# A change to a kernel

A Trainium2 kernel in raw Bass. Each change is traced through the code before it is run; then its result is given, and at the end why.

## The inputs

From the reference program:

~~~python
kernel_name = 'mk_conv_preact_d2_conv_nchw64_d5a6e7'
~~~

The reference program's inputs, by name, type and shape:

~~~text
x: float32 [8, 64, 256, 256]
L0_conv_w_LL: float32 [64, 64]
L0_conv_b_LL: float32 [64]
L0_conv_w_LH: float32 [64, 64]
L0_conv_b_LH: float32 [64]
L0_conv_w_HL: float32 [64, 64]
L0_conv_b_HL: float32 [64]
L0_conv_w_HH: float32 [64, 64]
L0_conv_b_HH: float32 [64]
L1_conv_weights1: float32 [64, 64, 32, 32]
L1_conv_weights2: float32 [64, 64, 32, 32]
~~~

## The kernel

This version passes the check below. Parts that the changes do not touch are left out, as marked.

~~~python
from contextlib import ExitStack
import concourse.bass as bass
# ... lines 3 to 8 stand in the diff
P = 128
B, C, H, W = 8, 64, 256, 256
MODES = 32
HP, WP = H // 2, W // 2
K2 = 2 * MODES
CHUNK = 8
CHUNKS = HP // CHUNK
PAIRS = CHUNKS // 2
GROUP = 4
GROUPS = HP // GROUP
GCOLS = GROUP * WP
QUADS = MODES // 4
EPS = 1e-5
HPITCH = P * W + 1024
OCT = C // 8
# ... lines 24 to 33 stand in the diff
        lo, hi = TABLE[name]
        t[rows, lo:hi] = a.reshape(a.shape[0], -1)
    part = np.arange(P)
    put("ident", np.eye(P))
    group = (part % C) // 2
    put("gavg", (group[:, None] == group[None, :]) / 4.0)
    put("half", 0.5 * np.eye(P))
    rows = np.concatenate([np.arange(MODES), H - MODES + np.arange(MODES)])
    space = np.arange(H)
    cosines = np.cos(np.pi * ((rows[:, None] * space[None, :]) % (2 * (H - 1))) / (H - 1))
    ends_space = np.where((space == 0) | (space == H - 1), 1.0, 2.0)
    ends_rows = np.where((rows == 0) | (rows == H - 1), 1.0, 2.0)
    forward = cosines * ends_space[None, :]
    inverse = cosines * ends_rows[:, None]
    even, odd = forward[:MODES, 0::2], forward[:MODES, 1::2]
# ... lines 49 to 57 stand in the diff
    put("power", np.full((P, 2), -0.5))
    return t.astype(np.float32)
def stage_one(nc, tab, x, mix_t, biases, x1_scr, spec_scr):
    with ExitStack() as ctx:
        def sb(name, shape):
            return ctx.enter_context(nc.sbuf_tensor(name, shape, F32))
        def sem(name):
            return ctx.enter_context(nc.semaphore(name))
        raw = [sb(f"raw{i}", [P, CHUNK, 2, WP]) for i in range(2)]
# ... lines 67 to 71 left out
        spec = sb("spec", [C, 2, MODES, MODES])
# ... lines 73 to 87 left out
        ps_mix = [ctx.enter_context(nc.psum_tensor(f"ps_mix{i}", [P, 512], F32)) for i in range(4)]
        ps_t = [ctx.enter_context(nc.psum_tensor(f"ps_t{i}", [P, 512], F32)) for i in range(2)]
        ps_aw = ctx.enter_context(nc.psum_tensor("ps_aw", [P, 512], F32))
# ... lines 91 to 116 left out
        spec_read = sem("spec_read")
        spec_ready = sem("spec_ready")
        spec_stored = sem("spec_stored")
# ... lines 120 to 122 left out
        block = ctx.enter_context(nc.Block())
        @block.sync
        def _(sp):
            for buf in range(2):
                sp.sem_inc(stored[buf], 16)
            for half in range(2):
                sp.dma_start(wraw[C * half:C * half + C], mix_t).then_inc(params_in, 16)
                sp.dma_start(braw[C * half:C * half + C], biases).then_inc(params_in, 16)
            def load(row, buf):
                sp.dma_start(raw[buf][:, :, :, :].rearrange("p r j w -> p (r j w)"), x[row, :, :].rearrange("a p m -> p (a m)")).then_inc(loaded[buf], 16)
            for buf in range(2):
                load(ds(buf, 1), buf)
            with sp.Fori(1, PAIRS) as k:
                for buf in range(2):
                    sp.wait_ge(low_done, 2 * k + buf - 1)
                    sp.wait_ge(high_done, 2 * k + buf - 1)
                    load(ds(2 * k + buf, 1), buf)
            def store(row, count, buf):
                sp.wait_ge(x1_ready, count)
                sp.dma_start(x1_scr[row, 0:P * W].rearrange("r (p w) -> p r w", w=W),
                             x1[buf][:, :, :, :].rearrange("p r j w -> p r (j w)")).then_inc(stored[buf], 16)
            with sp.Fori(0, PAIRS * (B - 1)) as k:
                for buf in range(2):
                    sp.wait_ge(low_done, 2 * k + CHUNKS + buf - 1)
                    sp.wait_ge(high_done, 2 * k + CHUNKS + buf - 1)
                    load(ds(2 * k + CHUNKS + buf, 1), buf)
                for buf in range(2):
                    store(ds((2 * k + buf) * CHUNK, CHUNK), 4 * k + 2 * buf + 2, buf)
            with sp.Fori(PAIRS * (B - 1), PAIRS * B) as k:
                for buf in range(2):
                    store(ds((2 * k + buf) * CHUNK, CHUNK), 4 * k + 2 * buf + 2, buf)
            for buf in range(2):
                sp.wait_ge(stored[buf], 16 * (PAIRS * B) + 16)
        @block.gpsimd
        def _(pool):
            def high(c, buf):
                v = raw[buf][:, :, :, :]
                for g in range(2):
                    out = lh[:, lh_cols(c, g, 1)].rearrange("p (r w) -> p r w", w=WP)
                    rows = slice(GROUP * g, GROUP * g + GROUP)
                    ins = pool.tensor_tensor(out, v[:, rows, 0, :], v[:, rows, 1, :], ALU.subtract)
                ins.then_inc(high_done, 1)
            def power(step):
                pool.wait_ge(var_ready, step)
                pool.tensor_tensor(rstd[:, :], var[:, :], tab("power"), ALU.pow).then_inc(pow_done, 1)
            pool.wait_ge(mats_ready, 1)
            with pool.Fori(0, PAIRS) as k:
                for buf in range(2):
                    pool.wait_ge(loaded[buf], 16 * k + 16)
                    high(2 * k + buf, buf)
            power(1)
            with pool.Fori(0, B - 1) as b:
                with pool.Fori(0, PAIRS) as k:
                    for buf in range(2):
                        pool.wait_ge(mixed, b * GROUPS + 4 * k + 2 * buf + 2)
                        pool.wait_ge(loaded[buf], (b * PAIRS + PAIRS + k) * 16 + 16)
                        high(2 * k + buf, buf)
                power(b + 2)
            power(B + 1)
        @block.vector
        def _(dve):
            links = [0]
            def link(ins):
                links[0] += 1
                ins.then_inc(chain, 1)
                dve.wait_ge(chain, links[0] if base[0] is None else base[0] + links[0])
            base = [None]
            for buf in range(2):
                dve.sem_inc(x1_stats[buf], 1)
            for half in range(2):
                dve.memset(st_x1[:, half, :], 1.0).then_inc(chain, 1)
# ... lines 194 to 199 left out
                    link(dve.scalar_tensor_tensor(mt[:, s, C * i:C * i + C], hi, tab("sign")[:, i:i + 1], lo,
                                                  ALU.mult, ALU.add))
# ... lines 202 to 206 left out
            dve.sem_inc(mats_ready, 1)
            PROLOGUE = links[0]
            def low(c, buf):
                v = raw[buf][:, :, :, :]
                for g in range(2):
                    out = lh[:, lh_cols(c, g, 0)].rearrange("p (r w) -> p r w", w=WP)
                    rows = slice(GROUP * g, GROUP * g + GROUP)
                    ins = dve.tensor_tensor(out, v[:, rows, 0, :], v[:, rows, 1, :], ALU.add)
                ins.then_inc(low_done, 1)
            def stats_x(c, n):
                dve.wait_ge(low_done, n)
                dve.wait_ge(high_done, n)
                for g in range(2):
                    for s in range(2):
                        ins = dve.bn_stats(st_x[:, s, ds(c * 12 + g * 6, 6)], lh[:, lh_cols(c, g, s)])
                ins.then_inc(x_stats, 1)
            def stats_x1(k, buf, count):
                dve.wait_ge(x1_ready, count)
                for g in range(2):
                    for s in range(2):
                        ins = dve.bn_stats(st_x1[:, s, ds(k * 24 + buf * 12 + g * 6, 6)],
                                           x1[buf][:, GROUP * g:GROUP * g + GROUP, s, :])
                ins.then_inc(x1_stats[buf], 1)
            STEPS = 10
# ... lines 231 to 234 left out
            def finalise(step, first):
                base[0], links[0] = (step - 1) * STEPS + first, 0
                dve.memset(sm[:, :, :], 0.0)
                for n, st in enumerate((st_x, st_x1)):
                    for s in range(2):
                        ins = dve.bn_aggr(agg[:, n, s, :], st[:, s, :].rearrange("p (g k) -> p g k", k=6))
# ... lines 241 to 247 left out
                dve.tensor_tensor(vec[:, 1, :], sm[:, 0, :], sm[:, 1, :], ALU.add).then_inc(vec_ready, 1)
                dve.wait_ge(group_sum, step)
                link(dve.tensor_copy(gst[:, :, :], ps_st[:, 0:4].rearrange("p (m n) -> p m n", m=2)))
                link(dve.tensor_tensor(sm[:, 0, :], gst[:, 0, :], gst[:, 0, :], ALU.mult))
                link(dve.tensor_tensor(sm[:, 1, :], gst[:, 1, :], tab("eps"), ALU.add))
                dve.tensor_tensor(var[:, :], sm[:, 1, :], sm[:, 0, :], ALU.subtract).then_inc(var_ready, 1)
                dve.wait_ge(pow_done, step)
                dve.tensor_tensor(rm[:, :], rstd[:, :], gst[:, 0, :], ALU.mult).then_inc(rm_ready, 1)
                for s in range(2):
                    ins = dve.scalar_tensor_tensor(wlh[:, s, :], mt[:, s, :], rstd[:, 0:1], tab("half"),
                                                   ALU.mult, ALU.add)
                ins.then_inc(wlh_ready, 1)
                dve.wait_ge(mean_mix, step)
                dve.tensor_tensor(bias[:, 0:1], bconst[:, 0:1], ps_st[:, 4:5], ALU.subtract).then_inc(bias_ready, 1)
                dve.wait_ge(rm_ready, step)
                link(dve.tensor_scalar(sm[:, 0, 0:1], rm[:, 1:2], float((2 * (H - 1)) * (2 * (W - 1))), None, ALU.mult))
                assert links[0] == STEPS
            def spectrum(b):
# ... lines 266 to 273 stand in the diff
                                  ALU.subtract).then_inc(spec_ready, 1)
            with dve.Fori(0, PAIRS) as k:
                for buf in range(2):
                    dve.wait_ge(loaded[buf], 16 * k + 16)
                    low(2 * k + buf, buf)
                    stats_x(2 * k + buf, 2 * k + buf + 1)
            stats_landed(CHUNKS, 0)
            finalise(1, PROLOGUE)
            with dve.Fori(0, B - 1) as b:
# ... lines 283 to 299 left out
        def _(pe):
            def mix(g, c, par, wait):
                wait()
                for s in range(2):
                    ins = pe.matmul(ps_mix[2 * par + s][:, :], wlh[:, s, :], lh[:, lh_cols(c, g, s)],
                                    start=True, stop=True)
                ins.then_inc(mixed, 1)
            def turn(buf, g, count, wait):
                pe.wait_ge(x1_ready, count)
                for pair in range(2):
                    wait(pair)
                    for r in range(2):
                        for s in range(2):
                            ins = pe.transpose(ps_t[pair][:, (2 * r + s) * P:(2 * r + s + 1) * P],
                                               x1[buf][:, GROUP * g + 2 * pair + r, s, :], tab("ident"))
                    ins.then_inc(turned, 1)
            def along_w(m, count):
                pe.wait_ge(x1t_ready, count)
                for pair in range(2):
                    for r in range(2):
                        col = (m * GROUP + 2 * pair + r) * MODES
                        for s in range(2):
                            ins = pe.matmul(ps_aw[:, col:col + MODES], x1t[pair][:, 2 * r + s, :],
                                            tab("dw")[:, s * MODES:(s + 1) * MODES],
                                            start=s == 0, stop=s == 1)
                ins.then_inc(w_done, 1)
            def moments(step):
# ... lines 327 to 343 stand in the diff
                        n = g0 + 4 * k + m
                        nx = m + 2
                        mix(nx % 2, 2 * k + nx // 2, nx % 2, lambda: pe.wait_ge(x1_ready, n + 1))
                        if m == 0:
                            pe.wait_ge(aw_ready, 8 * b + k + 8)
                        along_w(m, 2 * n + 2)
                        turn((m + 1) // 2 % 2, (m + 1) % 2, n + 2,
                             lambda pair: pe.wait_ge(x1t_ready, 2 * n + pair + 1))
                for m in range(4):
                    n = g0 + 4 * (PAIRS - 1) + m
                    nx = m + 2
                    if nx < 4:
# ... lines 356 to 361 stand in the diff
                             lambda pair: pe.wait_ge(x1t_ready, 2 * n + pair + 1))
                pe.wait_ge(aw_ready, 8 * b + 16)
                def along_h(q):
                    pe.wait_ge(awt_ready, 8 * b + 8 + q + 1)
                    for j in range(4):
                        l8 = 4 * (q % 2) + j
                        for i in range(2):
                            ins = pe.matmul(ps_mix[q // 2][0:C, l8 * K2:(l8 + 1) * K2],
                                            awt[q % 2][:, j, C * i:C * i + C],
                                            tab("dh")[:, K2 * i:K2 * i + K2], start=i == 0, stop=i == 1)
                    ins.then_inc(h_done, 1)
                for q in range(MODES // 4):
                    if q >= 2:
                        pe.wait_ge(awt_ready, 8 * b + 8 + q - 1)
                    for j in range(4):
                        l = 4 * q + j
# ... lines 378 to 387 stand in the diff
            act.sem_inc(awt_ready, 8)
            act.sem_inc(spec_read, 4)
            def take(par, buf, g, count, wait):
                act.wait_ge(mixed, count)
                wait()
                for s in range(2):
                    ins = act.activation(x1[buf][:, GROUP * g:GROUP * g + GROUP, s, :],
                                         ps_mix[2 * par + s][:, :].rearrange("p (r w) -> p r w", w=WP),
                                         ACT.Identity, bias=bias[:, s:s + 1])
                ins.then_inc(x1_ready, 1)
            def take_turned(count, done):
                for pair in range(2):
                    act.wait_ge(turned, 2 * count - 1 + pair)
                    if pair == 0:
                        act.wait_ge(w_done, done)
                    act.activation(x1t[pair][:, :, :].rearrange("p a q -> p (a q)"), ps_t[pair][:, :],
                                   ACT.Copy).then_inc(x1t_ready, 1)
# ... lines 405 to 407 left out
            act.sem_inc(w_done, 1)
            act.sem_inc(spec_stored, 32)
            with act.Fori(0, B) as b:
# ... lines 411 to 415 left out
                with act.Fori(0, PAIRS - 1) as k:
                    for m in range(4):
# ... lines 418 to 426 left out
                        if m == 3:
                            act.wait_ge(w_done, n + 2)
                            act.activation(aw[:, ds(k * 512, 512)], ps_aw[:, :], ACT.Copy).then_inc(aw_ready, 1)
# ... lines 430 to 440 left out
                act.activation(aw[:, (PAIRS - 1) * 512:PAIRS * 512], ps_aw[:, :], ACT.Copy).then_inc(aw_ready, 1)
                for q in range(MODES // 4):
                    act.wait_ge(aw_turned, 8 * b + q + 1)
                    if q >= 2:
                        act.wait_ge(h_done, 8 * b + q - 1)
                    act.activation(awt[q % 2][:, :, :].rearrange("p a q -> p (a q)"), ps_t[q % 2][:, :],
                                   ACT.Copy).then_inc(awt_ready, 1)
# ... lines 448 to 454 stand in the diff
        def sb(name, shape):
# ... lines 456 to 467 stand in the diff
        dve_read = sem("f_dve_read")
        f_stored = [sem(f"f_stored{i}") for i in range(2)]
        block = ctx.enter_context(nc.Block())
# ... lines 471 to 554 stand in the diff
        added = sem("added")
        even_done = sem("even_done")
        odd_done = sem("odd_done")
        out_stored = [sem(f"out_stored{i}") for i in range(4)]
        block = ctx.enter_context(nc.Block())
        STEPS = B * OCT
        TURNS = STEPS // 2
        @block.sync
        def _(sp):
            for buf in range(4):
                sp.sem_inc(out_stored[buf], 16)
            def load(rows, octet, buf):
                cols = ds((buf % 2 * C + 8 * octet) * W, 8 * W)
                sp.dma_start(xt[buf][:, :, :].rearrange("p o w -> p (o w)"), x1_scr[rows, cols])\
                  .then_inc(x1_in[buf], 16)
            def store(turn, buf):
                sp.wait_ge(even_done, 4 * turn + buf + 1)
                sp.wait_ge(odd_done, 4 * turn + buf + 1)
                sp.dma_start(out[ds(4 * turn + buf, 1), :, :].rearrange("a p m -> p (a m)"),
                             ot[buf][:, :, :, :].rearrange("p o j w -> p (o j w)")).then_inc(out_stored[buf], 16)
            PER = OCT // 2
            for buf in range(4):
                load(ds(0, HP), buf // 2, buf)
            with sp.Fori(0, B - 1) as b:
                with sp.Fori(0, PER - 1) as t:
                    for buf in range(4):
                        store(b * PER + t, buf)
                        load(ds(b * HP, HP), 2 * t + 2 + buf // 2, buf)
                for buf in range(4):
                    store(b * PER + PER - 1, buf)
                    load(ds(b * HP + HP, HP), buf // 2, buf)
            with sp.Fori(0, PER - 1) as t:
                for buf in range(4):
                    store((B - 1) * PER + t, buf)
                    load(ds((B - 1) * HP, HP), 2 * t + 2 + buf // 2, buf)
            for buf in range(4):
                store(B * PER - 1, buf)
            for buf in range(4):
                sp.wait_ge(out_stored[buf], 16 * TURNS + 16)
        @block.tensor
        def _(pe):
            def along_w(step, par):
# ... lines 597 to 684 stand in the diff
    f_scr = nc.dram_tensor("f_scr", (B, MODES, K2, C), F32, kind="Internal").ap()
    with nc.sbuf_tensor("table", [P, TABLE_COLS], F32) as table:
        def tab(name):
            lo, hi = TABLE[name]
            return table[:, lo:hi]
        with nc.semaphore("table_in") as table_in, nc.Block() as block:
            @block.sync
            def _(sp):
                sp.dma_start(table[:, :], constants).then_inc(table_in, 16)
                sp.wait_ge(table_in, 16)
        stage_one(nc, tab, x, mix_t, biases, x1_scr, spec_scr)
        stage_two(nc, weights, spec_scr, f_scr)
        stage_three(nc, tab, x1_scr, f_scr, out)
def kernel(x, L0_conv_w_LL, L0_conv_b_LL, L0_conv_w_LH, L0_conv_b_LH, L0_conv_w_HL, L0_conv_b_HL,
           L0_conv_w_HH, L0_conv_b_HH, L1_conv_weights1, L1_conv_weights2):
    import concourse.bacc as bacc
    from concourse.bass_utils import run_bass_kernel_spmd
    a = np.asarray
    xs = a(x).reshape(B, C, CHUNKS, CHUNK, 2, WP, 2).transpose(0, 2, 4, 1, 3, 6, 5)
# ... lines 704 to 715 stand in the diff
    args = [nc.dram_tensor(name, v.shape, F32, kind="ExternalInput").ap() for name, v in arrays.items()]
    out = nc.dram_tensor("out", (B * OCT * 2, P, 8 * W), F32, kind="ExternalOutput").ap()
    build(nc, *args, out)
    got = run_bass_kernel_spmd(nc, [arrays], core_ids=[0]).results[0]["out"]
    got = got.reshape(B, OCT, 2, HP, 8, 2, WP).transpose(0, 1, 4, 3, 2, 6, 5)
    return np.ascontiguousarray(got).reshape(B, C, H, W)
~~~

## The check

Each version is built for the chip and then run in the instruction-level simulator with its race detector on. The run must end, and the outputs must be finite and agree with the reference within bounds. A version can fail by a data race, a semaphore race, a deadlock, NaN or inf, wrong values, a read of memory that it has not written, or a refusal by the build. The simulator fills memory that was never written with NaN and refuses most reads of bytes that still belong to an earlier tile.

## Change 1, to the kernel above

~~~diff
--- before.py
+++ after.py
@@ -3,6 +3,7 @@
 from concourse import mybir
 import numpy as np
 F32 = mybir.dt.float32
+F32R = mybir.dt.float32r
 ALU = mybir.AluOpType
 ACT = mybir.ActivationFunctionType
 ds = bass.ds
@@ -24,10 +25,14 @@
 TABLE = {}
 _at = 0
 for _name, _width in (("ident", P), ("gavg", P), ("half", P), ("dw", 2 * MODES), ("dh", 2 * K2),
-                      ("ch", 2 * HP), ("cw", 2 * WP), ("sign", 2), ("eps", 2), ("power", 2)):
+                      ("ch", 4 * HP), ("cw", 4 * WP), ("sign", 2), ("eps", 2), ("power", 2)):
     TABLE[_name] = (_at, _at + _width)
     _at += _width
 TABLE_COLS = _at
+def split(a):
+    a = a.astype(np.float32)
+    top = ((a.view(np.uint32) + np.uint32(0x800)) & np.uint32(0xFFFFF000)).view(np.float32)
+    return top, a - top
 def table_of_constants():
     t = np.zeros((P, TABLE_COLS), np.float64)
     def put(name, a, rows=slice(0, P)):
@@ -49,9 +54,10 @@
     put("dw", np.stack([even + odd, even - odd]).transpose(2, 0, 1))
     put("dh", np.stack([forward[:, 0::2], forward[:, 1::2]]).transpose(2, 0, 1))
     ch = np.stack([inverse[:, 0::2], inverse[:, 1::2]], axis=1)
-    put("ch", np.concatenate([ch, ch]))
+    put("ch", np.tile(np.stack(split(ch), axis=1), (2, 1, 1, 1)))
     even, odd = inverse[:MODES, 0::2], inverse[:MODES, 1::2]
-    put("cw", np.stack([(even + odd) / 2, (even - odd) / 2], axis=1), slice(0, MODES))
+    cw = np.stack([(even + odd) / 2, (even - odd) / 2], axis=1)
+    put("cw", np.tile(np.stack(split(cw), axis=1), (2, 1, 1, 1)), slice(0, 2 * MODES))
     upper = np.where(part < C, 1.0, -1.0)
     put("sign", np.stack([upper, -upper], axis=1))
     put("eps", np.tile([[4 * EPS, EPS]], (P, 1)))
@@ -266,8 +272,8 @@
                 dve.wait_ge(spec_stored, 32 * b + 32)
                 for q in range(4):
                     dve.wait_ge(h_done, 8 * b + 2 * q + 2)
-                    out = spec[:, :, :, 8 * q:8 * q + 8].rearrange("o h k l -> o l (h k)")
-                    dve.tensor_scalar(out, ps_mix[q][0:C, :].rearrange("o (l k) -> o l k", l=8),
+                    out = spec[:, :, 8 * q:8 * q + 8, :].rearrange("o h l k -> o l h k")
+                    dve.tensor_scalar(out, ps_mix[q][0:C, :].rearrange("o (l h k) -> o l h k", l=8, h=2),
                                       rstd[0:C, 1:2], None, ALU.mult).then_inc(spec_read, 1)
                 dve.wait_ge(spec_read, 4 * b + 8)
                 dve.tensor_scalar(spec[:, 0, 0, 0:1], spec[:, 0, 0, 0:1], sm[0:C, 0, 0:1], None,
@@ -327,17 +333,19 @@
                 pe.wait_ge(vec_ready, step)
                 pe.matmul(ps_st[:, 0:4], tab("gavg"), vec[:, :, :].rearrange("p m n -> p (m n)"),
                           start=True, stop=True).then_inc(group_sum, 1)
+            def mix_mean(step):
                 pe.wait_ge(rm_ready, step)
                 pe.matmul(ps_st[:, 4:5], mt[:, 0, :], rm[:, 0:1], start=True, stop=True).then_inc(mean_mix, 1)
             pe.wait_ge(mats_ready, 1)
             moments(1)
+            mix_mean(1)
             with pe.Fori(0, B) as b:
                 g0 = b * GROUPS
                 def start_mix():
                     pe.wait_ge(wlh_ready, b + 1)
-                    pe.wait_ge(spec_read, 4 * b + 4)
+                    pe.wait_ge(spec_read, 4 * b + 2)
                 mix(0, 0, 0, start_mix)
-                mix(1, 0, 1, lambda: None)
+                mix(1, 0, 1, lambda: pe.wait_ge(spec_read, 4 * b + 4))
                 turn(0, 0, g0 + 1, lambda pair: pe.wait_ge(awt_ready, 8 * b + 8))
                 with pe.Fori(0, PAIRS - 1) as k:
                     for m in range(4):
@@ -356,6 +364,8 @@
                         mix(nx % 2, 2 * (PAIRS - 1) + nx // 2, nx % 2, lambda: pe.wait_ge(x1_ready, n + 1))
                     if m == 0:
                         pe.wait_ge(aw_ready, 8 * b + PAIRS - 1 + 8)
+                    if m == 3:
+                        moments(b + 2)
                     along_w(m, 2 * n + 2)
                     if m < 3:
                         turn((m + 1) // 2 % 2, (m + 1) % 2, n + 2,
@@ -378,10 +388,11 @@
                         ins = pe.transpose(ps_t[q % 2][:, j * P:(j + 1) * P],
                                            aw[:, l:l + (HP - 1) * MODES + 1:MODES], tab("ident"))
                     ins.then_inc(aw_turned, 1)
+                    if q == 0:
+                        mix_mean(b + 2)
                     if q >= 1:
                         along_h(q - 1)
                 along_h(MODES // 4 - 1)
-                moments(b + 2)
         @block.scalar
         def _(act):
             act.sem_inc(aw_ready, 8)
@@ -448,7 +459,7 @@
                 act.wait_ge(spec_ready, b + 1)
                 for half in range(2):
                     act.dma_start(spec_scr[:, half, :, ds(b, 1), :].rearrange("c o b m -> o c (b m)"),
-                                  spec[:, half, :, :].rearrange("o (c k) l -> o c (k l)", k=4)).then_inc(spec_stored, 16)
+                                  spec[:, half, :, :].rearrange("o (c l) k -> o c (l k)", l=4)).then_inc(spec_stored, 16)
             act.wait_ge(spec_stored, 32 * B + 32)
 def stage_two(nc, weights, spec_scr, f_scr):
     with ExitStack() as ctx:
@@ -456,12 +467,13 @@
             return ctx.enter_context(nc.sbuf_tensor(name, shape, F32))
         def sem(name):
             return ctx.enter_context(nc.semaphore(name))
-        wq = [sb(f"wq{i}", [P, 4, MODES, C]) for i in range(2)]
+        HALF = MODES // 2
+        wq = [[sb(f"wq{i}{h}", [P, HALF, 4, C]) for h in range(2)] for i in range(2)]
         sq = [sb(f"sq{i}", [P, 32, 4 * MODES]) for i in range(2)]
         fo = [sb(f"fo{i}", [P, 4, 512]) for i in range(2)]
         ps = [ctx.enter_context(nc.psum_tensor(f"ps_f{i}", [P, 512], F32)) for i in range(8)]
-        cleared = sem("sq_cleared")
-        w_in = [sem(f"wq_in{i}") for i in range(2)]
+        cleared = [sem(f"sq_cleared{i}") for i in range(2)]
+        w_in = [[sem(f"wq_in{i}{h}") for h in range(2)] for i in range(2)]
         s_in = [sem(f"sq_in{i}") for i in range(2)]
         done = sem("modes_done")
         act_read = sem("f_act_read")
@@ -471,84 +483,108 @@
         TURNS = QUADS // 2
         @block.sync
         def _(sp):
+            def load_w(row, par, h):
+                sp.dma_start(wq[par][h][:, :, :, :].rearrange("p k l o -> p (k l o)"),
+                             weights[row, h, :, :].rearrange("a p m -> p (a m)")).then_inc(w_in[par][h], 16)
             for par in range(2):
-                sp.sem_inc(f_stored[par], 128)
-            def load(row, par):
-                sp.dma_start(wq[par][:, :, :, :].rearrange("p k l o -> p (k l o)"),
-                             weights[row, :, :].rearrange("a p m -> p (a m)")).then_inc(w_in[par], 16)
-                for half in range(2):
-                    sp.dma_start(sq[par][C * half:C * half + C, B * half:B * half + B, :],
-                                 spec_scr[row, half, :, :, :].rearrange("a o b m -> (a o) b m"))\
-                      .then_inc(s_in[par], 16)
-            def store(kq, par):
-                sp.wait_ge(act_read, 4 * kq + 2 * par + 2 + 4)
-                sp.wait_ge(dve_read, 4 * kq + 2 * par + 2 + 4)
-                for g in range(4):
-                    for half in range(2):
-                        first = 32 * g + B * half
-                        k = ds(half * MODES + 4 * (2 * kq + par) + g, 1)
-                        sp.dma_start(f_scr[:, :, k, :].rearrange("b l k o -> b l (k o)"),
-                                     fo[par][first:first + B, :, :].rearrange("b q (l o) -> b (q l) o", o=C))\
-                          .then_inc(f_stored[par], 16)
-            sp.wait_ge(cleared, 2)
-            for par in range(2):
-                load(ds(par, 1), par)
+                for h in range(2):
+                    load_w(ds(par, 1), par, h)
             with sp.Fori(0, TURNS - 1) as kq:
                 for par in range(2):
-                    sp.wait_ge(done, 8 * kq + 4 * par + 4)
-                    load(ds(2 * kq + 2 + par, 1), par)
-                    store(kq, par)
-            for par in range(2):
-                store(TURNS - 1, par)
-            for par in range(2):
-                sp.wait_ge(f_stored[par], 128 * TURNS + 128)
+                    for h in range(2):
+                        sp.wait_ge(done, 8 * kq + 4 * par + 2 * h + 2)
+                        load_w(ds(2 * kq + 2 + par, 1), par, h)
+        @block.gpsimd
+        def _(pool):
+            pool.memset(sq[1][:, :, :], 0.0).then_inc(cleared[1], 1)
         @block.tensor
         def _(pe):
             with pe.Fori(0, TURNS) as kq:
                 for par in range(2):
-                    pe.wait_ge(w_in[par], 16 * kq + 16)
                     pe.wait_ge(s_in[par], 32 * kq + 32)
                     for octet in range(4):
+                        if octet % 2 == 0:
+                            pe.wait_ge(w_in[par][octet // 2], 16 * kq + 16)
                         pe.wait_ge(act_read if octet < 2 else dve_read, 4 * kq + 2 * par + octet % 2 + 1)
-                        for l8 in range(8):
+                        for k8 in range(8):
                             for g in range(4):
-                                l = 8 * octet + l8
-                                ins = pe.matmul(ps[4 * par + octet][32 * g:32 * g + 32, l8 * C:(l8 + 1) * C],
-                                                sq[par][:, :, g * MODES + l], wq[par][:, g, l, :],
+                                k = 8 * octet + k8
+                                ins = pe.matmul(ps[4 * par + octet][32 * g:32 * g + 32, k8 * C:(k8 + 1) * C],
+                                                sq[par][:, :, g * MODES + k],
+                                                wq[par][octet // 2][:, k % HALF, g, :],
                                                 start=True, stop=True)
                         ins.then_inc(done, 1)
-        def copies(eng, octets, read, copy):
-            eng.sem_inc(read, 4)
-            with eng.Fori(0, TURNS) as kq:
-                for par in range(2):
-                    eng.wait_ge(f_stored[par], 128 * kq + 128)
-                    for octet in octets:
-                        eng.wait_ge(done, 8 * kq + 4 * par + octet + 1)
-                        copy(fo[par][:, octet, :], ps[4 * par + octet][:, :]).then_inc(read, 1)
         @block.scalar
         def _(act):
-            copies(act, (0, 1), act_read, lambda out, in_: act.activation(out, in_, ACT.Copy))
+            for par in range(2):
+                act.sem_inc(f_stored[par], 128)
+            def load_s(row, par):
+                for half in range(2):
+                    act.dma_start(sq[par][C * half:C * half + C, B * half:B * half + B, :],
+                                  spec_scr[row, half, :, :, :].rearrange("a o b m -> (a o) b m"))\
+                       .then_inc(s_in[par], 16)
+            def store(kq, par):
+                act.wait_ge(act_read, 4 * kq + 2 * par + 2 + 4)
+                act.wait_ge(dve_read, 4 * kq + 2 * par + 2 + 4)
+                for g in range(4):
+                    for half in range(2):
+                        first = 32 * g + B * half
+                        l = ds(4 * (2 * kq + par) + g, 1)
+                        act.dma_start(f_scr[:, l, half * MODES:(half + 1) * MODES, :]
+                                      .rearrange("b l k o -> b (l k o)"),
+                                      fo[par][first:first + B, :, :].rearrange("b q m -> b (q m)"))\
+                           .then_inc(f_stored[par], 16)
+            for par in range(2):
+                act.wait_ge(cleared[par], 1)
+                load_s(ds(par, 1), par)
+            def turn(kq, par, reload):
+                act.wait_ge(f_stored[par], 128 * kq + 128)
+                for octet in range(2):
+                    act.wait_ge(done, 8 * kq + 4 * par + octet + 1)
+                    act.activation(fo[par][:, octet, :], ps[4 * par + octet][:, :], ACT.Copy).then_inc(act_read, 1)
+                act.wait_ge(done, 8 * kq + 4 * par + 4)
+                if reload:
+                    load_s(ds(2 * kq + 2 + par, 1), par)
+                store(kq, par)
+            act.sem_inc(act_read, 4)
+            with act.Fori(0, TURNS - 1) as kq:
+                for par in range(2):
+                    turn(kq, par, True)
+            for par in range(2):
+                turn(TURNS - 1, par, False)
+            for par in range(2):
+                act.wait_ge(f_stored[par], 128 * TURNS + 128)
         @block.vector
         def _(dve):
-            for par in range(2):
-                dve.memset(sq[par][:, :, :], 0.0).then_inc(cleared, 1)
-            copies(dve, (2, 3), dve_read, lambda out, in_: dve.tensor_copy(out, in_))
+            dve.memset(sq[0][:, :, :], 0.0).then_inc(cleared[0], 1)
+            dve.sem_inc(dve_read, 4)
+            with dve.Fori(0, TURNS) as kq:
+                for par in range(2):
+                    dve.wait_ge(f_stored[par], 128 * kq + 128)
+                    for octet in (2, 3):
+                        dve.wait_ge(done, 8 * kq + 4 * par + octet + 1)
+                        dve.tensor_copy(fo[par][:, octet, :], ps[4 * par + octet][:, :]).then_inc(dve_read, 1)
 def stage_three(nc, tab, x1_scr, f_scr, out):
     with ExitStack() as ctx:
-        def sb(name, shape):
-            return ctx.enter_context(nc.sbuf_tensor(name, shape, F32))
+        def sb(name, shape, dt=F32):
+            return ctx.enter_context(nc.sbuf_tensor(name, shape, dt))
         def sem(name):
             return ctx.enter_context(nc.semaphore(name))
+        chr_ = sb("chr", [P, 2, 2, HP], F32R)
+        cwr = sb("cwr", [K2, 2, W], F32R)
         f = sb("f", [MODES, K2, C])
-        fq = [sb(f"fq{i}", [MODES, 8, K2]) for i in range(2)]
-        gw = [sb(f"gw{i}", [P, 4, W]) for i in range(2)]
+        fq = [sb(f"fq{i}", [K2, 8, 2, K2], F32R) for i in range(2)]
+        gw = [sb(f"gw{i}", [P, 8 * W], F32R) for i in range(2)]
         xt = [sb(f"xt{i}", [P, 8, W]) for i in range(4)]
         ot = [sb(f"ot{i}", [P, 8, 2, WP]) for i in range(4)]
-        ps_g = [ctx.enter_context(nc.psum_tensor(f"ps_g{i}", [P, 512], F32)) for i in range(4)]
+        ps_g = [ctx.enter_context(nc.psum_tensor(f"ps_g{i}", [P, 1024], F32)) for i in range(2)]
         ps_o = [ctx.enter_context(nc.psum_tensor(f"ps_o{i}", [P, 1024], F32)) for i in range(2)]
+        consts = sem("consts")
         f_in = sem("f_in")
+        top_ready = sem("top_ready")
         fq_ready = sem("fq_ready")
         g_done = sem("g_done")
+        g_top = sem("g_top")
         gw_ready = sem("gw_ready")
         h_out = sem("h_out")
         x1_in = [sem(f"x1_in{i}") for i in range(4)]
@@ -597,88 +633,141 @@
                 pe.wait_ge(fq_ready, step + 1)
                 for half in range(2):
                     pe.wait_ge(gw_ready, 2 * step + half + 1)
-                    for j in range(2):
-                        ins = pe.matmul(ps_g[2 * par + half][:, j * W:(j + 1) * W],
-                                        fq[par][:, 4 * half + 2 * j:4 * half + 2 * j + 2, :],
-                                        tab("cw")[0:MODES, :], start=True, stop=True)
+                    for o in range(4):
+                        columns = fq[par][:, 4 * half + o, :, :].rearrange("p a k -> p (a k)")
+                        for part in range(2):
+                            ins = pe.matmul(ps_g[half][:, o * W:(o + 1) * W], columns, cwr[:, part, :],
+                                            start=part == 0, stop=part == 1)
                     ins.then_inc(g_done, 1)
-            def along_h(step, par):
-                pe.wait_ge(gw_ready, 2 * step + 2 + 4)
-                for i in range(2):
-                    for r in range(2):
-                        pe.wait_ge(added, 4 * step + 2 * i + r + 1)
-                        rows = slice(K2 * r, K2 * r + K2)
-                        for half in range(2):
-                            ins = pe.matmul(ps_o[r][:, half * 512:half * 512 + 512],
-                                            tab("ch")[rows, i * HP:(i + 1) * HP],
-                                            gw[par][rows, 2 * half:2 * half + 2, :], start=True, stop=True)
-                        ins.then_inc(h_out, 1)
+            def along_h(step, par, i):
+                for half in range(2):
+                    if i == 0:
+                        pe.wait_ge(gw_ready, 2 * step + half + 1 + 2)
+                    pe.wait_ge(added, 4 * step + 2 * i + half + 1)
+                    for bank in range(2):
+                        col = half * 1024 + bank * 512
+                        for part in range(2):
+                            ins = pe.matmul(ps_o[half][:, bank * 512:bank * 512 + 512],
+                                            chr_[:, part, i, :], gw[par][:, col:col + 512],
+                                            start=part == 0, stop=part == 1)
+                    ins.then_inc(h_out, 1)
+            pe.wait_ge(consts, 2)
             along_w(0, 0)
             with pe.Fori(0, TURNS - 1) as t:
-                along_w(2 * t + 1, 1)
-                along_h(2 * t, 0)
-                along_w(2 * t + 2, 0)
-                along_h(2 * t + 1, 1)
+                for par in range(2):
+                    along_h(2 * t + par, par, 0)
+                    along_w(2 * t + par + 1, 1 - par)
+                    along_h(2 * t + par, par, 1)
+            along_h(STEPS - 2, 0, 0)
             along_w(STEPS - 1, 1)
-            along_h(STEPS - 2, 0)
-            along_h(STEPS - 1, 1)
+            along_h(STEPS - 2, 0, 1)
+            along_h(STEPS - 1, 1, 0)
+            along_h(STEPS - 1, 1, 1)
         @block.scalar
         def _(act):
-            act.sem_inc(gw_ready, 4)
             act.sem_inc(h_out, 8)
             def load_f(row):
                 act.dma_start(f[:, :, :], f_scr[row, :, :, :].rearrange("a l k o -> (a l) k o")).then_inc(f_in, 16)
-            def pick(step, octet, par):
-                act.activation(fq[par][:, :, :], f[:, :, ds(octet * 8, 8)].rearrange("l k o -> l o k"),
-                               ACT.Copy).then_inc(fq_ready, 1)
+            def pick(octet, par):
+                for side in range(2):
+                    ins = act.activation(fq[par][0:MODES, :, side, :],
+                                         f[:, :, ds(octet * 8, 8)].rearrange("l k o -> l o k"), ACT.Copy)
+                ins.then_inc(top_ready, 1)
             def take(step, par):
                 act.wait_ge(h_out, 4 * step + 4)
                 for half in range(2):
                     act.wait_ge(g_done, 2 * step + half + 1)
-                    act.activation(gw[par][:, 2 * half:2 * half + 2, :].rearrange("p j w -> p (j w)"),
-                                   ps_g[2 * par + half][:, :], ACT.Copy).then_inc(gw_ready, 1)
+                    act.activation(gw[par][:, half * 1024:half * 1024 + 1024], ps_g[half][:, :],
+                                   ACT.Copy).then_inc(g_top, 1)
+            load_f(ds(0, 1))
+            act.activation(cwr[:, :, :].rearrange("p a w -> p (a w)"), tab("cw")[0:K2, :], ACT.Copy).then_inc(consts, 1)
+            act.activation(chr_[:, :, :, :].rearrange("p a i r -> p (a i r)"), tab("ch"), ACT.Copy)\
+               .then_inc(consts, 1)
+            act.wait_ge(f_in, 16)
+            pick(0, 0)
             def element(b, following):
-                act.wait_ge(f_in, 16 * b + 16)
+                first = b * OCT
                 with act.Fori(0, OCT // 2 - 1) as t:
-                    for par in range(2):
-                        pick(b * OCT + 2 * t + par, 2 * t + par, par)
-                        take(b * OCT + 2 * t + par, par)
-                pick(b * OCT + OCT - 2, OCT - 2, 0)
-                take(b * OCT + OCT - 2, 0)
-                pick(b * OCT + OCT - 1, OCT - 1, 1)
+                    pick(2 * t + 1, 1)
+                    take(first + 2 * t, 0)
+                    pick(2 * t + 2, 0)
+                    take(first + 2 * t + 1, 1)
+                pick(OCT - 1, 1)
+                take(first + OCT - 2, 0)
                 if following is not None:
-                    act.wait_ge(fq_ready, b * OCT + OCT)
+                    act.wait_ge(fq_ready, first + OCT)
                     load_f(following)
-                take(b * OCT + OCT - 1, 1)
-            load_f(ds(0, 1))
+                    act.wait_ge(f_in, 16 * b + 32)
+                    pick(0, 0)
+                take(first + OCT - 1, 1)
             with act.Fori(0, B - 1) as b:
                 element(b, ds(b + 1, 1))
             element(B - 1, None)
         @block.vector
         def _(dve):
             dve.sem_inc(added, 2)
-            with dve.Fori(0, TURNS) as t:
-                for buf in range(4):
-                    unit = 4 * t + buf
-                    dve.wait_ge(x1_in[buf], 16 * t + 16)
-                    v = xt[buf][:, :, :].rearrange("p (j r) w -> p r j w", r=2)
-                    for r in range(2):
-                        dve.wait_ge(h_out, 2 * unit + r + 1 + 8)
-                        dve.tensor_tensor(v[:, r, :, :], v[:, r, :, :],
-                                          ps_o[r][:, :].rearrange("p (j w) -> p j w", w=W), ALU.add)\
-                           .then_inc(added, 1)
-                    dve.wait_ge(added, 2 * unit + 2 + 2)
-                    dve.wait_ge(out_stored[buf], 16 * t + 16)
-                    dve.tensor_tensor(ot[buf][:, :, 0, :], xt[buf][:, :, 0:WP], xt[buf][:, :, WP:W],
-                                      ALU.add).then_inc(even_done, 1)
+            dve.sem_inc(gw_ready, 2)
+            def rest(step, par):
+                low = slice(K2, P)
+                for half in range(2):
+                    dve.wait_ge(g_top, 2 * step + half + 1)
+                    part = gw[par][low, half * 1024:half * 1024 + 1024]
+                    dve.tensor_tensor(part, ps_g[half][low, :], part.bitcast(F32), ALU.subtract).then_inc(gw_ready, 1)
+            def unit(t, buf):
+                unit = 4 * t + buf
+                dve.wait_ge(x1_in[buf], 16 * t + 16)
+                for half in range(2):
+                    dve.wait_ge(h_out, 2 * unit + half + 1 + 8)
+                    part = xt[buf][:, 4 * half:4 * half + 4, :].rearrange("p o w -> p (o w)")
+                    dve.tensor_tensor(part, part, ps_o[half][:, :], ALU.add).then_inc(added, 1)
+                dve.wait_ge(added, 2 * unit + 2 + 2)
+                dve.wait_ge(out_stored[buf], 16 * t + 16)
+                dve.tensor_tensor(ot[buf][:, :, 0, :], xt[buf][:, :, 0:WP], xt[buf][:, :, WP:W],
+                                  ALU.add).then_inc(even_done, 1)
+            rest(0, 0)
+            with dve.Fori(0, TURNS - 1) as t:
+                unit(t, 0)
+                rest(2 * t + 1, 1)
+                unit(t, 1)
+                unit(t, 2)
+                rest(2 * t + 2, 0)
+                unit(t, 3)
+            unit(TURNS - 1, 0)
+            rest(STEPS - 1, 1)
+            for buf in range(1, 4):
+                unit(TURNS - 1, buf)
         @block.gpsimd
         def _(pool):
-            with pool.Fori(0, TURNS) as t:
-                for buf in range(4):
-                    pool.wait_ge(added, 2 * (4 * t + buf) + 2 + 2)
-                    pool.wait_ge(out_stored[buf], 16 * t + 16)
-                    pool.tensor_tensor(ot[buf][:, :, 1, :], xt[buf][:, :, 0:WP], xt[buf][:, :, WP:W],
-                                       ALU.subtract).then_inc(odd_done, 1)
+            def rest_of_f(step, octet, par):
+                pool.wait_ge(top_ready, step + 1)
+                for side in range(2):
+                    ins = pool.tensor_tensor(fq[par][MODES:K2, :, side, :],
+                                             f[:, :, ds(octet * 8, 8)].rearrange("l k o -> l o k"),
+                                             fq[par][0:MODES, :, side, :].bitcast(F32), ALU.subtract)
+                ins.then_inc(fq_ready, 1)
+                pool.wait_ge(fq_ready, step + 1)
+            def odd(t, buf):
+                pool.wait_ge(added, 2 * (4 * t + buf) + 2 + 2)
+                pool.wait_ge(out_stored[buf], 16 * t + 16)
+                pool.tensor_tensor(ot[buf][:, :, 1, :], xt[buf][:, :, 0:WP], xt[buf][:, :, WP:W],
+                                   ALU.subtract).then_inc(odd_done, 1)
+            PER = OCT // 2
+            rest_of_f(0, 0, 0)
+            rest_of_f(1, 1, 1)
+            def turn(t, step, octet):
+                for par in range(2):
+                    odd(t, 2 * par)
+                    if step is not None:
+                        pool.wait_ge(odd_done, 4 * t + 2 * par + 1)
+                        rest_of_f(step + par, octet + par, par)
+                    odd(t, 2 * par + 1)
+            with pool.Fori(0, B - 1) as b:
+                with pool.Fori(0, PER - 1) as t:
+                    turn(b * PER + t, b * OCT + 2 * t + 2, 2 * t + 2)
+                turn(b * PER + PER - 1, b * OCT + OCT, 0)
+            with pool.Fori(0, PER - 1) as t:
+                turn((B - 1) * PER + t, (B - 1) * OCT + 2 * t + 2, 2 * t + 2)
+            turn(TURNS - 1, None, None)
 def build(nc, x, mix_t, biases, weights, constants, out):
     x1_scr = nc.dram_tensor("x1_scr", (B * HP, HPITCH), F32, kind="Internal").ap()
     spec_scr = nc.dram_tensor("spec_scr", (QUADS, 2, C, B, 4 * MODES), F32, kind="Internal").ap()
@@ -704,12 +793,12 @@
     mix = np.stack([a(w).T for w in (L0_conv_w_LL, L0_conv_w_LH, L0_conv_w_HL, L0_conv_w_HH)], axis=1)
     biases = np.stack([a(v) for v in (L0_conv_b_LL, L0_conv_b_LH, L0_conv_b_HL, L0_conv_b_HH)], axis=1)
     ws = np.stack([a(L1_conv_weights1), a(L1_conv_weights2)])
-    ws = ws.reshape(2, C, C, QUADS, 4, MODES).transpose(3, 0, 1, 4, 5, 2)
+    ws = ws.reshape(2, C, C, 2, MODES // 2, QUADS, 4).transpose(5, 3, 0, 1, 4, 6, 2)
     arrays = {
         "x": np.ascontiguousarray(xs).reshape(B * CHUNKS, P, CHUNK * W),
         "mix_t": np.ascontiguousarray(mix),
         "biases": np.ascontiguousarray(biases),
-        "weights": np.ascontiguousarray(ws).reshape(QUADS, P, 4 * MODES * C),
+        "weights": np.ascontiguousarray(ws).reshape(QUADS, 2, P, 2 * MODES * C),
         "constants": table_of_constants(),
     }
     nc = bacc.Bacc("TRN2", target_bir_lowering=False, num_devices=1)
~~~

### Trace

1. Inventory.
- Table: `ch` and `cw` double to 512 columns each; `split` makes top and rest parts; `cw` now fills rows 0:64.
- Stage one: `spec` goes from [o,h,k,l] to [o,h,l,k]. `moments` splits into `moments` and `mix_mean`, moved before `along_w(3)` and after turn q=0. The `spec_read` wait becomes 4b+2, then 4b+4.
- Stage two: quads over l, `wq` in halves with `w_in[par][h]`, two `cleared` semaphores, and S loads and stores on the scalar queue.
- Stage three: F32R `chr`, `cwr`, `fq`, `gw`; `ps_g` is two 1024-column tensors; new `consts`, `top_ready`, `g_top`; a new order on the tensor, scalar, vector and gpsimd engines.
- Host: new `ws` permutation.

2. Do the shapes of the table agree? `ch` is (64,2,128); `split` stacked gives (64,2,2,128) and the tile gives 128 rows of 512. `cw` gives (32,2,2,128), tiled to 64 rows of 512. `chr_` [P,2,2,HP] and `cwr` [64,2,256] match, part outermost.

3. Space. Stage one gains 2048 B of table, which is now 1606 columns, 6424 B. Forming shapes from use: `lh` 131072, `raw` 16384, `x1` 16384, `x1t` 4096, `spec` 8192, `aw` 16384, `awt` 4096, `wraw`+`mt`+`wlh` 3072, statistics 3072. That is 202752, with the table 209176, plus a few hundred bytes of small tensors. Against about 208 KiB about 3.3 KB remains. The declarations are partly left out, so this is an estimate. Stage three is about 108 KiB plus table. PSUM there is 2·2+2·2 = 8 banks.

4. Spec layout. `along_h(q)` writes l = 8(q//2)+l8 at `l8*K2`, so `ps_mix[q]` is (l,h,k) for l 8q..8q+7. The out view `o l h k` matches. The DC element [0,0,0] is unchanged. The store groups four l by 32 k, 128 elements, matching `4 * MODES`.

5. Is `spec_read` 4b+2 enough? Initial 4; at b=1, 6 means q=0,1 were read, freeing `ps_mix[0]` and `[1]`, which par 0 writes. Par 1 writes banks 2 and 3 behind 4b+4 = 8. Enough.

6. Can `moments(b+2)` at m=3 hang? It needs `vec_ready`, so all x1 statistics of element b. The turn at m=2 (n=30 locally) already waited `x1_ready` for group 32, and the last mix is at m=1. Next-element low and high need only `mixed` and loads. The vector loop body (283 to 299) is left out, but `spectrum` uses `rstd` and `sm` of that finalise, as printed. Nothing printed that feeds `vec_ready` waits on `along_w(3)`.
`finalise` rewrites `wlh` after `group_sum`; that matmul is behind every mix of the element, and matmuls complete in program order. `bias` is rewritten after all x1 was seen ready.
`ps_st`: `mix_mean` waits `rm_ready`, which follows the linked copy of `ps_st[:, 0:4]`; column 4 is read after `mean_mix`. The next `moments` waits a later `vec_ready`. No bank overlap.

7. Stage two data. `ws` reshapes k as (2,16), l as (8,4); transpose (5,3,0,1,4,6,2) gives lq, khalf, side, in, k16, l4, out: 16·4·64 = 4096 = `2 * MODES * C`. The matmul takes `wq[par][octet//2][:, k % HALF, g, :]` with `sq` column g·32+k, the same l=4·row+g and k. The output goes to partitions 32g, columns k8·64. The store sends 8 rows of 2048 to `f_scr[:, l, half*32:...]`, also 32·64. Right.

8. Stage two counts. Turn kq=0, par 0: PE needs s_in 32, w_in 16. `done` reaches 2 after octets 0 and 1, when `wq[0][0]` reloads; 4 for h=1. Par 1: 6, 8. kq=1 awaits w_in 32, with one transfer per semaphore in flight. S reload is behind `done` 8kq+4par+4. `act_read` starts at 4; PE at kq=1, par 0 needs 5, the first copy of kq=0. Store kq=0 par 0 waits 6 on both counts. `f_stored` starts 128; the vector wait 128kq+128 passes before the next store issues, because that store needs `dve_read`. Last: 128·5. `cleared[0]` is raised by vector, `cleared[1]` by pool, each awaited before the DMA onto `sq`. No cycle.

9. Stage three, `fq`. `pick(0,0)` writes rows 0:32, `top_ready` 1; pool writes rows 32:64 as f minus top, `fq_ready` 1; PE reads all 64. Overwrite: `pick(2t+2, 0)` follows `take(first+2t, 0)`, which saw `g_done` for that step, and pick on par 1 follows the previous par 1 take. Pool's two inputs both start at partition 0 in SBUF. Pool reads rows written by ACT, behind `top_ready`.
Is `f` reloaded too soon? `act.wait_ge(fq_ready, first + OCT)` covers all eight pool reads; the next `f_in` wait is 16b+32. Pool reaches rest 7 in turn t=2 after unit 10, which is step 5, needing nothing past ACT's wait before `take(7)`.

10. `ps_g` and `gw`. `gw_ready` starts 2: along_w(0) needs 1 and 2; along_w(1) needs 3 and 4, meaning `rest(0)` read each half. ACT reads `ps_g[half]`, increments `g_top`, then vector reads rows 64:128, so no two engines share the bank. `columns` is 128 wide with two copies of k, so both partition halves hold G; the upper 64 become the rest. With `chr_` rows repeated this sums (top+rest)·(ch top+ch rest). `take(2)` waits `h_out` 12 = 8+4, all of along_h(0), so `gw[0]` is free. along_h(0,0) waits `gw_ready` 3, 4, the initial 2 plus rest(0).

11. Is there a cycle in the engine orders? PE: h(0,0), w(1), h(0,1), h(1,0), w(2), h(1,1). Vector: rest 0, unit 0, rest 1, unit 1, unit 2, rest 2, unit 3. w(2) needs gw_ready 5,6 from rest 1, passed. take(2) needs h(0) and w(2). h(1,1) needs `added` 7,8; initial 2 plus units 0 to 2 is 8. h(2,0) needs 9, after unit 3; unit 3 needs h(1,1), issued before. Tail: h(62,0), w(63), h(62,1), h(63,0), h(63,1) against unit 0, rest 63, units 1 to 3. Matches. Pool at t=31 has no rest; `fq_ready` ends at 64.

12. Accumulation: part 0 and part 1 are adjacent in each column range, so another range's start cannot split a group. 256-column pieces stay inside a bank, 512 fill one. The o order (4·half+o) matches `xt[..., 4*half:4*half+4, :]`. F32R operands are all written by ACT, vector or pool as F32R, so they are rounded on write; subtractions read the F32 bitcast. The vector op has one PSUM input and one SBUF input at partition 64. The Trainium skill does not state every F32R matmul rule, so a builder refusal stays a small risk.

13. Weighing. No fault was found. Residual risks are the stage one space estimate and F32R rules. The riskiest new access is the vector read of `ps_g[half][low, :]` beside ACT and the next `along_w`; `dve.wait_ge(g_top, 2 * step + half + 1)` and PE's `gw_ready` wait close it. The forecast is a pass.

Verdict before the run: it passes the check (chance of passing: 83 in 100).

### Result

The version passed the check.

## Why change 1 passed

A near version failed with a data race:

~~~text
RaceCondition: Serialization hazard (Pool instruction with Q7 core 0 writing SBUF partitions 32-47 then Pool instruction with Q7 core 2 writing SBUF partitions 32-47): the earlier instruction is Pool instruction #282 and engine Pool is only synchronized with Pool instructions through #280 when the current instruction issues; two Q7 cores both reading, or both writing, the same 16 SBUF partitions at the same time can corrupt data and hang the Pool engine (seen on trn2 hardware). Make the Pool engine wait for the earlier instruction's completion before it issues the current one.
Earlier instruction:
[cut]
~~~

From that version to this one (the hunks that bear on the fault; one other is left out):

~~~diff
--- before.py
+++ after.py
@@ -742,4 +746,5 @@
                                              fq[par][0:MODES, :, side, :].bitcast(F32), ALU.subtract)
                 ins.then_inc(fq_ready, 1)
+                pool.wait_ge(fq_ready, step + 1)
             def odd(t, buf):
                 pool.wait_ge(added, 2 * (4 * t + buf) + 2 + 2)
@@ -749,24 +754,19 @@
             PER = OCT // 2
             rest_of_f(0, 0, 0)
+            rest_of_f(1, 1, 1)
+            def turn(t, step, octet):
+                for par in range(2):
+                    odd(t, 2 * par)
+                    if step is not None:
+                        pool.wait_ge(odd_done, 4 * t + 2 * par + 1)
+                        rest_of_f(step + par, octet + par, par)
+                    odd(t, 2 * par + 1)
             with pool.Fori(0, B - 1) as b:
                 with pool.Fori(0, PER - 1) as t:
-                    for par in range(2):
-                        rest_of_f(b * OCT + 2 * t + par + 1, 2 * t + par + 1, 1 - par)
-                        for i in range(2):
-                            odd(b * PER + t, 2 * par + i)
-                rest_of_f(b * OCT + OCT - 1, OCT - 1, 1)
-                for i in range(2):
-                    odd(b * PER + PER - 1, i)
-                rest_of_f(b * OCT + OCT, 0, 0)
-                for i in range(2):
-                    odd(b * PER + PER - 1, 2 + i)
+                    turn(b * PER + t, b * OCT + 2 * t + 2, 2 * t + 2)
+                turn(b * PER + PER - 1, b * OCT + OCT, 0)
             with pool.Fori(0, PER - 1) as t:
-                for par in range(2):
-                    rest_of_f((B - 1) * OCT + 2 * t + par + 1, 2 * t + par + 1, 1 - par)
-                    for i in range(2):
-                        odd((B - 1) * PER + t, 2 * par + i)
-            rest_of_f(STEPS - 1, OCT - 1, 1)
-            for buf in range(4):
-                odd(TURNS - 1, buf)
+                turn((B - 1) * PER + t, (B - 1) * OCT + 2 * t + 2, 2 * t + 2)
+            turn(TURNS - 1, None, None)
 def build(nc, x, mix_t, biases, weights, constants, out):
     x1_scr = nc.dram_tensor("x1_scr", (B * HP, HPITCH), F32, kind="Internal").ap()
~~~

The easiest place to break was Pool's own queue in stage three. `rest_of_f` writes `fq[par][MODES:K2, ...]`, which starts at partition 32, so by the message's rule (Q7 cores counted from the operand's start) core 0 writes partitions 32-47. `odd` writes `ot[buf][:, :, 1, :]` on all 128 partitions, from partition 0, so core 2 writes 32-47. The tensors differ, but two cores can write the same 16 partitions at once.

In the near version, a `rest_of_f` was followed by `odd` with waits only on `added` and `out_stored`; neither is raised by the preceding `rest_of_f`. The message names core 0 then core 2 writing 32-47, which fits that order; the earlier instruction, #282, is likely the second subtraction of a `rest_of_f`.

Now `pool.wait_ge(fq_ready, step + 1)` follows the increment on the second subtraction. The first call needs 1, the second 2, the last 64. The reverse order is held by `pool.wait_ge(odd_done, 4 * t + 2 * par + 1)`: 1 and 3 in turn 0, 121 and 123 in turn 30, exactly the number of `odd` calls issued so far. No shown run tests that direction alone. The skill page on GPSIMD supports the basis: consecutive Pool instructions are no barrier between cores. The partition rule itself comes from the message.

On a chip. No chip run of this version is shown, and a pass in the simulator leaves that open.

The trace in hindsight. The forecast was right. Steps 9 to 11 decided it by closing the handovers between engines. Step 9 noted "Pool's two inputs both start at partition 0" but did not compare the output starts, 32 in `rest_of_f` and 0 in `odd`, and step 13 named a vector read as riskiest; the Pool pair was left unexamined. Step 3 rested on left-out declarations and step 6 partly on a left-out vector body. The pass settles the build doubts of steps 3 and 12, space and F32R operands, for this builder.

To carry over. When a change adds Pool instructions whose SBUF operands start at a nonzero partition beside ones that start at 0, map cores from each operand's start and look for a completion wait between neighbours in both directions, even when the tensors differ.
